# A change to a kernel

A Trainium2 kernel in Tile for eight cores. Each change is traced through the code before it is run; then its result is given, and at the end why.

## The inputs

From the reference program:

~~~python
kernel_name = 'mk_decoder_preln_d1_seqx_r4_62aa09'
~~~

The reference program's inputs, by name, type and shape, before any split over the cores:

~~~text
x: bfloat16 [16, 256, 512]
ctx_2048: bfloat16 [16, 256, 512]
L0_attn_w_down_q: bfloat16 [384, 512]
L0_attn_b_down_q: bfloat16 [384]
L0_attn_w_up_q: bfloat16 [512, 384]
L0_attn_b_up_q: bfloat16 [512]
L0_attn_w_down_kv: bfloat16 [128, 512]
L0_attn_b_down_kv: bfloat16 [128]
L0_attn_w_up_k: bfloat16 [512, 128]
L0_attn_b_up_k: bfloat16 [512]
L0_attn_w_up_v: bfloat16 [512, 128]
L0_attn_b_up_v: bfloat16 [512]
L0_attn_wq_r: bfloat16 [512, 384]
L0_attn_bq_r: bfloat16 [512]
L0_attn_wk_r: bfloat16 [512, 128]
L0_attn_bk_r: bfloat16 [512]
L0_attn_wo: bfloat16 [512, 512]
L0_attn_bo: bfloat16 [512]
L0_xattn_ssm_kernel: bfloat16 [32, 512]
L0_xattn_D: bfloat16 [32]
L0_ffn_router_w: bfloat16 [512, 16]
L0_ffn_gate_w: bfloat16 [16, 512, 192]
L0_ffn_up_w: bfloat16 [16, 512, 192]
L0_ffn_down_w: bfloat16 [16, 192, 512]
~~~

## The kernel

This version passes the check below.

~~~python
import numpy as np
from contextlib import ExitStack
import concourse.bass as bass
import concourse.tile as tile
from concourse import mybir
from concourse.libnrt import PhysicalAddress, logical_to_physical_core_id
from concourse.replica_groups import get_dma_mask_from_physical
F32 = mybir.dt.float32
F32R = mybir.dt.float32r
BF = mybir.dt.bfloat16
I32 = mybir.dt.int32
U32 = mybir.dt.uint32
AF = mybir.ActivationFunctionType
ALU = mybir.AluOpType
AX = mybir.AxisListType
P = 128
D = 512
NT = 4
NE = 16
FF = 192
SL = 64
def input_shard_spec():
    b = ("core_a", "core_b", "hbm")
    return {"x": (b, None, None), "ctx_2048": (b, None, None)}
def _rope_tables():
    exps = np.arange(0, 4, 2, dtype=np.float64)
    tn = (1.0 / (10000.0**exps / 512.0)).astype(np.float32)
    ang = np.outer(np.arange(256, dtype=np.float32), tn).astype(np.float32).astype(np.float64)
    cos, sin = np.cos(ang), np.sin(ang)
    tab = np.zeros((64, 256), np.float32)
    for f in range(4):
        i = f // 2
        tab[f] = cos[:, i] - 1.0
        tab[32 + f] = (-sin[:, i]) if f % 2 == 0 else sin[:, i]
    return tab
def kernel(tc, ins, outs):
    import ml_dtypes
    nc = tc.nc
    out = outs[0]
    PE, V, A, G, S = nc.tensor, nc.vector, nc.scalar, nc.gpsimd, nc.sync
    eye = np.eye(P, dtype=np.float32)
    sel = np.zeros((P, P), np.float32)
    psel = np.zeros((P, P), np.float32)
    for c in range(4):
        sel[c, c] = 1.0
        sel[32 + c, c] = 1.0
        psel[c, c] = 1.0
        psel[c ^ 1, 32 + c] = 1.0
    upper = np.triu(np.ones((P, P), np.float32), 1)
    s4 = np.zeros((P, 4), np.float32)
    for j in range(4):
        for g in range(4):
            s4[32 * j + g, g] = 1.0
    iota16 = np.tile(np.arange(NE, dtype=np.float32), (P, 1))
    slot = np.tile(np.repeat(np.arange(SL, dtype=np.float32) - 256.0, 4), (P, 1))
    cst = np.concatenate([eye, psel, sel, upper, s4, iota16, slot], axis=1)
    NC = cst.shape[1]
    cdram = nc.inline_tensor(np.ascontiguousarray(cst.astype(ml_dtypes.bfloat16)), name="consts")
    rdram = nc.inline_tensor(_rope_tables(), name="ropetab")
    kscr = nc.dram_tensor("kscr", [32, 640], BF)
    es = ExitStack()
    pc = es.enter_context(tc.tile_pool(name="pc", bufs=1))
    pw = es.enter_context(tc.tile_pool(name="pw", bufs=2))
    ar = es.enter_context(tc.tile_pool(name="arena", bufs=1))
    ph = {"es": None}
    def phase(nb, no=0):
        if ph["es"] is not None:
            ph["es"].close()
        e_ = ph["es"] = ExitStack()
        n = ph["n"] = ph.get("n", 0) + 1
        def pool(kind, bufs):
            return e_.enter_context(
                tc.tile_pool(name=f"{kind}{n}", bufs=bufs, space=bass.MemoryType.PSUM, reuse_waits="tile")
            )
        ph["pp"] = pool("pp", nb)
        if no:
            ph["o"] = pool("po", no)
    def bank(dt=F32, shape=(P, 512)):
        return ph["pp"].tile(list(shape), dt, name="bank", tag="bank")
    def obank():
        return ph["o"].tile([P, 512], F32, name="ob", tag="ob")
    phase(8)
    R1, R2, R3 = 0, 74 * 1024, 120 * 1024
    cur = {}
    def at(region, shape, dt, name, off=None, bufs=1):
        n = int(np.prod(shape[1:])) * mybir.dt.size(dt)
        if off is not None:
            cur[region] = off
        o = cur.get(region, 0)
        cur[region] = o + -(-n // 32) * 32 * bufs
        return ar.tile(list(shape), dt, name=name, tag=name, offset=region + o, bufs=bufs)
    A.preload_act_table_set("natural_log_exp_and_others")
    xb = pc.tile([P, NT, D], BF, name="xb")
    xv = ins["x"][:, :, :].rearrange("b (s p) d -> p (b s) d", p=P)
    S.dma_start(xb[:, 0:2, :], xv[:, 0:2, :])
    C = pc.tile([P, NC], BF, name="C")
    A.dma_start(C[:], cdram[:, :])
    S.dma_start(xb[:, 2:4, :], xv[:, 2:4, :])
    eyeB, pselB, selB, upB = C[:, 0:128], C[:, 128:256], C[:, 256:384], C[:, 384:512]
    W = {}
    def load_nat(name, rows, cols, region=R1):
        t = at(region, (P, rows // P, cols), BF, "n_" + name)
        S.dma_start(t[:], ins["L0_attn_" + name][:, :].rearrange("(r p) c -> p r c", p=P))
        W[name] = t
    load_nat("w_down_q", 384, 512)
    load_nat("w_down_kv", 128, 512)
    kn = at(R1, (32, 640), BF, "kn")
    G.memset(kn[:], 0.0)
    S.dma_start(kn[:, 127:639], ins["L0_xattn_ssm_kernel"][:, :])
    dn = pc.tile([32, 1], BF, name="dn")
    S.dma_start(dn[:], ins["L0_xattn_D"][:].rearrange("(p o) -> p o", o=1))
    cx = at(R1, (P, NT, D), BF, "cx")
    S.dma_start(cx[:], ins["ctx_2048"][:, :, :].rearrange("b (s p) d -> p (b s) d", p=P))
    bT = at(R1, (24, P), BF, "bT")
    r0 = 0
    for name, n in (("b_down_q", 3), ("b_down_kv", 1), ("b_up_q", 4), ("bq_r", 4), ("b_up_k", 4), ("bk_r", 4), ("b_up_v", 4)):
        S.dma_start(bT[r0 : r0 + n, :], ins["L0_attn_" + name][:].rearrange("(r p) -> r p", p=P))
        r0 += n
    load_nat("w_up_k", 512, 128)
    load_nat("wk_r", 512, 128)
    load_nat("w_up_q", 512, 384)
    load_nat("wq_r", 512, 384)
    tab = at(R1, (64, 256), F32, "tab")
    S.dma_start(tab[:], rdram[:, :])
    brow = at(R1, (1, D), BF, "brow")
    S.dma_start(brow[:], ins["L0_attn_bo"][:].rearrange("(o d) -> o d", o=1))
    load_nat("w_up_v", 512, 128)
    rwB = pc.tile([P, 4, NE], BF, name="rwB")
    S.dma_start(rwB[:], ins["L0_ffn_router_w"][:, :].rearrange("(k p) e -> p k e", p=P))
    load_nat("wo", 512, 512)
    epsT = pc.tile([P, 1], F32, name="epsT")
    V.memset(epsT[:], 1e-5)
    oneB = pc.tile([P, P], BF, name="oneB")
    V.memset(oneB[:], 1.0)
    eyeF = pc.tile([P, P], F32, name="eyeF")
    V.tensor_copy(eyeF[:], eyeB)
    io16 = pc.tile([P, NE], F32, name="io16")
    G.tensor_copy(io16[:], C[:, 516 : 516 + NE])
    slots = C[:, 516 + NE : 516 + NE + 4 * SL]
    selR = at(R1, (P, P), F32R, "selR")
    G.tensor_copy(selR[:], selB)
    seltR = at(R2, (P, 4, P), F32R, "seltR")
    for g in range(4):
        G.tensor_copy(seltR[:, g, :], C[:, 512 + g : 513 + g].to_broadcast([P, P]))
    rw = pc.tile([P, 4, NE], F32R, name="rw")
    G.tensor_copy(rw[:], rwB[:])
    nhalf = pc.tile([P, 1], F32, name="nhalf")
    V.memset(nhalf[:], -0.5)
    def ln_stats(src, pool=False):
        st = pw.tile([P, 6], F32, name="st", tag="st", bufs=4)
        V.bn_stats(st[:], src)
        mv = pw.tile([P, 2], F32, name="mv", tag="mv", bufs=4)
        V.bn_aggr(mv[:], st[:])
        rs = pw.tile([P, 2], F32, name="rs", tag="rs", bufs=4)
        if pool:
            G.tensor_scalar(rs[:, 1:2], mv[:, 1:2], 1e-5, None, op0=ALU.add)
            G.tensor_tensor(rs[:, 0:1], rs[:, 1:2], nhalf[:], op=ALU.pow)
            return mv[:, 0:1], rs[:, 0:1]
        A.activation(rs[:, 1:2], mv[:, 1:2], AF.Ln, bias=epsT[:, 0:1])
        A.activation(rs[:, 0:1], rs[:, 1:2], AF.Exp, scale=-0.5)
        return mv[:, 0:1], rs[:, 0:1]
    xnT = at(R1, (P, 4, 512), F32R, "xnT")
    mvs = pc.tile([P, NT, 2], F32, name="mvs")
    rss = pc.tile([P, 2, NT], F32, name="rss")
    for t0 in range(0, NT, 2):
        for t in range(t0, t0 + 2):
            st = pw.tile([P, 6], F32, name="st", tag="st", bufs=4)
            V.bn_stats(st[:], xb[:, t, :])
            V.bn_aggr(mvs[:, t, :], st[:])
        A.activation(rss[:, 1, t0 : t0 + 2], mvs[:, t0 : t0 + 2, 1], AF.Ln, bias=epsT[:, 0:1])
        A.activation(rss[:, 0, t0 : t0 + 2], rss[:, 1, t0 : t0 + 2], AF.Exp, scale=-0.5)
    for t in range(NT):
        mean, rstd = mvs[:, t, 0:1], rss[:, 0, t : t + 1]
        xn = at(R1, (P, D), F32, "xn", bufs=2) if t == 0 else ar.tile([P, D], F32, name="xn", tag="xn", bufs=2, offset=xn_off)
        if t == 0:
            xn_off = R1 + cur[R1] - 2 * 2048
        V.tensor_scalar(xn[:], xb[:, t, :], mean, rstd, op0=ALU.subtract, op1=ALU.mult)
        tp = bank()
        for k in range(4):
            PE.transpose(tp[:, 128 * k : 128 * k + 128], xn[:, 128 * k : 128 * k + 128], eyeF[:])
        A.copy(xnT[:, :, 128 * t : 128 * t + 128], tp[:].rearrange("p (k c) -> p k c", k=4))
    evi = [0]
    def evac(dst, src):
        evi[0] += 1
        if evi[0] % 2:
            V.tensor_copy(dst, src)
        else:
            A.copy(dst, src)
    def wtrans(names, cblks, rblks, dt, name, region=R1):
        T = at(region, (P, cblks, rblks * P), dt, name)
        for cb in range(cblks):
            b_ = bank()
            for r in range(rblks):
                for i, n in enumerate(names):
                    PE.matmul(
                        b_[:, P * r : P * r + P],
                        lhsT=W[n][:, r, P * cb : P * cb + P],
                        rhs=eyeB,
                        start=(i == 0),
                        stop=(i == len(names) - 1),
                    )
            evac(T[:, cb, :], b_[:, : rblks * P])
        return T
    def wrope(n, cblks, name):
        T = at(R1, (P, cblks, P), F32R, name)
        b_ = bank()
        for cb in range(cblks):
            PE.matmul(b_[:, P * cb : P * cb + P], lhsT=W[n][:, 0, P * cb : P * cb + P], rhs=pselB, start=True, stop=True)
        evac(T[:].rearrange("p a b -> p (a b)"), b_[:, : cblks * P])
        return T
    WdqT = wtrans(["w_down_q"], 4, 3, F32R, "WdqT")
    WdkvT = wtrans(["w_down_kv"], 4, 1, F32R, "WdkvT")
    bP = pc.tile([P, 24], F32, name="bP")
    b_ = bank()
    PE.matmul(b_[:, 0:24], lhsT=bT[:], rhs=C[0:24, 0:24], start=True, stop=True)
    V.tensor_copy(bP[:], b_[:, 0:24])
    bdq, bdkv = bP[:, 0:3], bP[:, 3:4]
    bq = pc.tile([P, 4], F32, name="bq")
    V.tensor_add(bq[:], bP[:, 4:8], bP[:, 8:12])
    bk = pc.tile([P, 4], F32, name="bk")
    V.tensor_add(bk[:], bP[:, 12:16], bP[:, 16:20])
    brB = pc.tile([P, 2], BF, name="brB")
    V.tensor_copy(brB[:, 0:1], bP[:, 8:9])
    V.tensor_copy(brB[:, 1:2], bP[:, 16:17])
    b_ = bank()
    PE.matmul(b_[:, 0:2], lhsT=pselB, rhs=brB[:], start=True, stop=True)
    rb = pc.tile([P, 2], F32, name="rb")
    V.tensor_copy(rb[:], b_[:, 0:2])
    V.tensor_add(kn[:, 127:128], kn[:, 127:128], dn[:])
    S.dma_start(kscr[:, :], kn[:])
    y = at(R3, (P, 4, 32, 2, 40), BF, "y")
    cw = at(R3, (P, 4, 32, 2, 12), BF, "cw")
    cr_off = cur[R1]
    cur[R1] += 2048
    for t in range(NT):
        b, hh = t // 2, t % 2
        cr = ar.tile([P, D], BF, name="cr", tag="cr", bufs=2, offset=R1 + cr_off)
        G.tensor_copy(cr[:], cx[:, t, ::-1])
        tb = bank(BF, (P, 4, 16, 8))
        for k in range(4):
            PE.transpose(
                tb[:, k, :, :].rearrange("p a b -> p (a b)"), cr[:, P * (3 - k) : P * (3 - k) + P], eyeB
            )
        A.copy(cw[:, :, 16 * hh : 16 * hh + 16, b, 0:8], tb[:])
        A.copy(cw[:, :, 16 * hh : 16 * hh + 16, b, 8:12], tb[:, :, :, 0:4])
    Toff = cur[R3]
    cur[R3] += 3 * 4096
    kvoff = cur[R3]
    cur[R3] += 3 * 5120
    conv_state = {}
    def conv_load(hq):
        T = ar.tile([P, 4, 512], BF, name="T", tag="T", bufs=3, offset=R3 + Toff)
        S.dma_start(T[:], bass.AP(kscr, 640 * 4 * hq, [[1, P], [640, 4], [1, 512]]))
        conv_state[("T", hq)] = T
    def conv_kv(ho, eng):
        kv = ar.tile([P, 4, 8, 2, 5, 8], BF, name="kv", tag="kv", bufs=3, offset=R3 + kvoff)
        c8 = cw[:, :, 8 * ho : 8 * ho + 8, :, :].rearrange("p m h b i -> p m (h b) i")
        for d in range(5):
            eng.tensor_mul(
                kv[:, :, :, :, d, :].rearrange("p m h b i -> p m (h b) i"), c8[:, :, :, 0:8], c8[:, :, :, d : d + 8]
            )
        conv_state[("kv", ho)] = kv
    def conv_head(h, use_act):
        T, kv = conv_state[("T", h // 4)], conv_state[("kv", h // 8)]
        b_ = bank(F32, (P, 4, 80))
        for d in range(4):
            PE.matmul(
                b_[:, d:4, :],
                lhsT=T[:, h % 4, P * d : P * d + P],
                rhs=kv[:, 0 : 4 - d, h % 8, :, :, :].rearrange("p m b d i -> p m (b d i)"),
                start=(d == 0),
                stop=(d == 3),
                skip_group_check=True,
            )
        dst = y[:, :, h, :, :].rearrange("p l b c -> p l (b c)")
        if use_act:
            A.copy(dst, b_[:])
        else:
            V.tensor_copy(dst, b_[:])
    ckT = at(R1, (P, 512), F32R, "ckT")
    b_ = bank()
    for k in range(4):
        PE.matmul(b_[:], lhsT=WdkvT[:, k, :], rhs=xnT[:, k, :], start=(k == 0), stop=(k == 3))
    A.activation(ckT[:], b_[:], AF.Identity, bias=bdkv[:, 0:1])
    cqT = at(R1, (P, 3, 512), F32R, "cqT")
    for m in range(3):
        b_ = bank()
        for k in range(4):
            PE.matmul(b_[:], lhsT=WdqT[:, k, P * m : P * m + P], rhs=xnT[:, k, :], start=(k == 0), stop=(k == 3))
        A.activation(cqT[:, m, :], b_[:], AF.Identity, bias=bdq[:, m : m + 1])
    for hq in range(3):
        conv_load(hq)
    conv_kv(0, V)
    conv_kv(1, G)
    WkT = wtrans(["w_up_k", "wk_r"], 1, 4, F32R, "WkT")
    WrkT = wrope("wk_r", 1, "WrkT")
    WqT = wtrans(["w_up_q", "wq_r"], 3, 4, F32R, "WqT")
    WrqT = wrope("wq_r", 3, "WrqT")
    WvT = wtrans(["w_up_v"], 1, 4, F32R, "WvT")
    rt = ar.tile([64, 2, 512], F32R, name="rt", tag="rt", offset=xn_off)
    def up(WT, WrT, src, nk, bias, rbc, ri, name):
        T = at(R2, (P, 4, 512), F32R, name)
        ab = bank()
        for k in range(nk):
            PE.matmul(ab[:], lhsT=WrT[:, k, :], rhs=src(k), start=(k == 0), stop=(k == nk - 1))
        for b in range(2):
            V.scalar_tensor_tensor(
                rt[:, ri, 256 * b : 256 * b + 256],
                ab[0:64, 256 * b : 256 * b + 256],
                rbc[0:64, :],
                tab[:],
                op0=ALU.add,
                op1=ALU.mult,
            )
        for g in (1, 2, 3, 0):
            b_ = bank()
            for k in range(nk):
                PE.matmul(
                    b_[:],
                    lhsT=WT[:, k, P * g : P * g + P],
                    rhs=src(k),
                    start=(k == 0),
                    stop=(k == nk - 1 and g > 0),
                )
            if g == 0:
                PE.matmul(b_[:], lhsT=selR[0:64, :], rhs=rt[:, ri, :], start=False, stop=True)
            A.activation(T[:, g, :], b_[:], AF.Identity, bias=bias[:, g : g + 1])
        return T
    kT = up(WkT, WrkT, lambda k: ckT[:], 1, bk, rb[:, 1:2], 0, "kT")
    qT = up(WqT, WrqT, lambda k: cqT[:, k, :], 3, bq, rb[:, 0:1], 1, "qT")
    vS = at(R2, (P, NT, D), BF, "vS")
    att_off = cur[R2]
    for t in range(NT):
        b_ = bank()
        PE.matmul(b_[:], lhsT=ckT[:, P * t : P * t + P], rhs=WvT[:, 0, :], start=True, stop=True)
        evac(vS[:, t, :], b_[:])
    cur[R2] = 38 * 1024
    woT = wtrans(["wo"], 4, 4, BF, "woT", region=R2)
    bvB = pc.tile([P, 4], BF, name="bvB")
    V.tensor_copy(bvB[:], bP[:, 20:24])
    b_ = bank()
    for g in range(4):
        PE.matmul(b_[0:1, :], lhsT=bvB[:, g : g + 1], rhs=woT[:, g, :], start=(g == 0), stop=(g == 3))
    crow = pc.tile([1, D], F32R, name="crow")
    V.tensor_add(crow[:], b_[0:1, :], brow[:])
    oneR = pc.tile([1, P], F32R, name="oneR")
    V.tensor_copy(oneR[:], oneB[0:1, :])
    x1 = pc.tile([P, NT, D], F32R, name="x1")
    eyeR = pc.tile([P, P], F32R, name="eyeR")
    G.tensor_copy(eyeR[:], eyeB)
    aT = at(R2, (P, 4, 512), BF, "aT")
    cur[R2] = att_off
    scale = 1.0 / np.sqrt(32.0)
    mx = at(R2, (P, 2, 2, P), F32, "mx")
    V.memset(mx[:], 0.0)
    nm = at(R2, (P, 512), F32R, "nm")
    pToff = R2 + cur[R2]
    cur[R2] += 3 * 4096
    def att_scores(b, g):
        sb = [bank() for j in range(4)]
        for qh in range(2):
            for j in range(4):
                PE.matmul(
                    sb[j][:, 256 * qh : 256 * qh + 256],
                    lhsT=qT[32 * j : 32 * j + 32, g, 256 * b + P * qh : 256 * b + P * qh + P],
                    rhs=kT[32 * j : 32 * j + 32, g, 256 * b : 256 * b + 256],
                    start=True,
                    stop=True,
                )
        for j in range(4):
            V.reduce_max(
                mx[:, b, :, 32 * j + g],
                sb[j][:].rearrange("p (q k) -> p q k", q=2),
                axis=AX.X,
            )
    def att_max(b):
        b_ = bank()
        for qh in range(2):
            PE.transpose(b_[:, P * qh : P * qh + P], mx[:, b, qh, :], eyeF[:])
        A.mul(nm[:, 256 * b : 256 * b + 256], b_[:, :256], -1.0)
    def att_exp(b, g):
        pT = ar.tile([P, 4, 2, 256], BF, name="pT", tag="pT", bufs=3, offset=pToff)
        sb = [bank() for j in range(4)]
        for kb in range(2):
            for j in range(4):
                PE.matmul(
                    sb[j][:, 256 * kb : 256 * kb + 256],
                    lhsT=kT[32 * j : 32 * j + 32, g, 256 * b + P * kb : 256 * b + P * kb + P],
                    rhs=qT[32 * j : 32 * j + 32, g, 256 * b : 256 * b + 256],
                    start=True,
                    stop=False,
                )
            for j in range(4):
                PE.matmul(
                    sb[j][:, 256 * kb : 256 * kb + 256],
                    lhsT=seltR[32 * j : 32 * j + 32, g, :],
                    rhs=nm[32 * j : 32 * j + 32, 256 * b : 256 * b + 256],
                    start=False,
                    stop=True,
                )
        for j in range(4):
            A.activation(
                pT[:, j, :, :].rearrange("p k q -> p (k q)"), sb[j][:], AF.Exp, scale=float(scale)
            )
        return pT
    def att_pv(b, g, pT):
        o_ = bank()
        for den in range(2):
            for kb in range(2):
                for j in range(4):
                    h = 4 * g + j
                    PE.matmul(
                        o_[32 * j : 32 * j + 32, 256 * den : 256 * den + 256],
                        lhsT=oneB[:, 0:32] if den else vS[:, 2 * b + kb, 32 * h : 32 * h + 32],
                        rhs=pT[:, j, kb, :],
                        start=(kb == 0),
                        stop=(kb == 1),
                    )
        rc = pw.tile([P, 256], F32, name="rc", tag="rc")
        A.activation(rc[:], o_[:, 256:512], AF.Ln)
        A.activation(rc[:], rc[:], AF.Exp, scale=-1.0)
        V.tensor_mul(aT[:, g, 256 * b : 256 * b + 256], o_[:, 0:256], rc[:])
    qw = pc.tile([P, 4, NT, 16, 12], BF, name="qw")
    st8 = {}
    def ln_apply(dst, src, mean, rstd):
        nb = pw.tile([P, 1], F32, name="nb", tag="nb", bufs=4)
        G.tensor_scalar(nb[:], mean, rstd, -1.0, op0=ALU.mult, op1=ALU.mult)
        A.activation(dst, src, AF.Identity, bias=nb[:, 0:1], scale=rstd)
    def stA(t):
        b_ = bank()
        for g in range(4):
            PE.matmul(b_[:], lhsT=aT[:, g, P * t : P * t + P], rhs=woT[:, g, :], start=(g == 0), stop=False)
        PE.matmul(b_[:], lhsT=oneR[:], rhs=crow[:], start=False, stop=False)
        PE.matmul(b_[:], lhsT=eyeB, rhs=xb[:, t, :], start=False, stop=True)
        mean, rstd = ln_stats(b_[:], t >= 2)
        A.copy(x1[:, t, :], b_[:])
        qx = pw.tile([P, D], BF, name="qx", tag="qx")
        if t < 2:
            V.tensor_scalar(qx[:], b_[:], mean, rstd, op0=ALU.subtract, op1=ALU.mult)
        else:
            ln_apply(qx[:], b_[:], mean, rstd)
        st8[t] = qx
    def stB(t):
        qx = st8[t]
        tb = bank(BF, (P, 4, 16, 8))
        for k in range(4):
            PE.transpose(tb[:, k, :, :].rearrange("p a b -> p (a b)"), qx[:, P * k : P * k + P], eyeB)
        A.copy(qw[:, :, t, :, 0:8], tb[:])
        A.copy(qw[:, :, t, :, 8:12], tb[:, :, :, 0:4])
    x2 = x1[:].bitcast(F32)
    def stC(t):
        b, hh = t // 2, t % 2
        hs = slice(16 * hh, 16 * hh + 16)
        pr = ar.tile([P, 8, 4, 16, 8], BF, name="pr", tag="pr", bufs=2, offset=R1 + 49152)
        yy = y[:, :, hs, b, :].rearrange("p l h (d i) -> p d l h i", d=5)
        q_ = qw[:, :, t, :, :]
        for d in range(5):
            V.tensor_mul(pr[:, d, :, :, :], yy[:, d], q_[:, :, :, d : d + 8])
        for d in range(1, 4):
            V.tensor_mul(pr[:, 4 + d, :, :, d:8], yy[:, d, :, :, 0 : 8 - d], q_[:, :, :, 0 : 8 - d])
            V.tensor_mul(pr[:, 4 + d, :, :, 0:d], yy[:, d, :, :, 8 - d : 8], q_[:, :, :, 8 - d : 8])
        st8[t] = pr
    def stD(t):
        pr = st8[t]
        b_ = st8[t] = bank()
        for i in range(8):
            for lb in range(4):
                PE.matmul(
                    b_[:, P * lb : P * lb + P],
                    lhsT=pr[:, i, lb, :, :].rearrange("p h i -> p (h i)"),
                    rhs=eyeB,
                    start=(i == 0 and lb == 0),
                    stop=False,
                    skip_group_check=True,
                )
        PE.matmul(b_[:], lhsT=eyeR[:], rhs=x1[:, t, :], start=False, stop=True, skip_group_check=True)
    masks = pc.tile([P, NT, NE], BF, name="masks")
    fT_ = {}
    fB, pms, wsel, selT, selW = {}, {}, {}, {}, {}
    def stE(t):
        b_ = st8[t]
        mean, rstd = ln_stats(b_[:], True)
        A.copy(x2[:, t, :], b_[:])
        f = ar.tile([P, D], F32, name="f", tag="f", bufs=2, offset=R3 + Toff)
        ln_apply(f[:], b_[:], mean, rstd)
        fB[t] = pc.tile([P, D], BF, name=f"fB{t}")
        G.tensor_copy(fB[t][:], f[:])
        st8[t] = f
    def stF(t):
        f = st8[t]
        tp = bank()
        for k in range(4):
            PE.transpose(tp[:, P * k : P * k + P], f[:, P * k : P * k + P], eyeF[:])
        fT = ar.tile([P, 4, P], F32R, name="fT", tag="fT", bufs=2, offset=R3 + Toff + 4096)
        A.copy(fT[:], tp[:].rearrange("p (k c) -> p k c", k=4))
        fT_[t] = fT
        lg = bank(F32, (P, NE))
        for k in range(4):
            PE.matmul(lg[:], lhsT=fT[:, k, :], rhs=rw[:, k, :], start=(k == 0), stop=(k == 3))
        L = lg
        m8 = pw.tile([P, 8], F32, name="m8", tag="m8")
        i8 = pw.tile([P, 8], U32, name="i8", tag="i8")
        V.max(m8[:], L[:])
        V.max_index(i8[:], m8[:], L[:])
        i2 = pw.tile([P, 2], F32, name="i2", tag="i2")
        V.tensor_copy(i2[:], i8[:, 0:2])
        oh = pw.tile([P, 2, NE], F32, name="oh", tag="oh")
        V.tensor_tensor(
            oh[:],
            io16[:].rearrange("p (o e) -> p o e", o=1).to_broadcast([P, 2, NE]),
            i2[:].rearrange("p (k o) -> p k o", o=1).to_broadcast([P, 2, NE]),
            op=ALU.is_equal,
        )
        V.tensor_add(masks[:, t, :], oh[:, 0, :], oh[:, 1, :])
        dz = pw.tile([P, 2], F32, name="dz", tag="dz")
        G.tensor_sub(dz[:, 0:1], m8[:, 0:1], m8[:, 1:2])
        st8[t] = (oh, dz)
    def stW(t):
        oh, dz = st8[t]
        A.activation(dz[:, 1:2], dz[:, 0:1], AF.Tanh, scale=0.5)
        wt = pw.tile([P, 2], F32, name="wt", tag="wt")
        G.tensor_scalar(wt[:, 0:1], dz[:, 1:2], 0.5, 0.5, op0=ALU.mult, op1=ALU.add)
        G.tensor_scalar(wt[:, 1:2], dz[:, 1:2], -0.5, 0.5, op0=ALU.mult, op1=ALU.add)
        ju = pw.tile([P, 2, NE], F32, name="ju", tag="ju")
        G.tensor_mul(ju[:], oh[:], wt[:].rearrange("p (k o) -> p k o", o=1).to_broadcast([P, 2, NE]))
        wsel[t] = pc.tile([P, NE], BF, name=f"wsel{t}")
        G.tensor_add(wsel[t][:], ju[:, 0, :], ju[:, 1, :])
    def stG(t):
        po = bank(F32, (P, NE))
        t0 = t - t % 2
        if t % 2:
            PE.matmul(po[:], lhsT=oneB[:], rhs=masks[:, t0, :], start=True, stop=False)
        PE.matmul(po[:], lhsT=upB, rhs=masks[:, t, :], start=(t == t0), stop=True)
        pms[t] = pc.tile([P, NE], BF, name=f"pm{t}")
        V.scalar_tensor_tensor(pms[t][:], masks[:, t, :], -256.0, po[:], op0=ALU.mult, op1=ALU.add)
        selT[t] = select(ar.tile([P, 4, SL, 4], BF, name="selT", tag="selT", bufs=4, offset=R1 + 65536), pms[t], slots)
    def over_c(v):
        return v.rearrange("p (i o e) -> p i o e", i=4, o=1).to_broadcast([P, 4, SL, 4])
    def select(dst, pm, slots_):
        V.tensor_tensor(
            dst[:],
            over_c(pm[:]),
            slots_.rearrange("p (o c e) -> p o c e", o=1, e=4).to_broadcast([P, 4, SL, 4]),
            op=ALU.is_equal,
        )
        return dst
    def weigh(dst, sel_, t):
        G.tensor_mul(
            dst[:],
            sel_[:].rearrange("p i c e -> p i e c"),
            wsel[t][:].rearrange("p (i e o) -> p i e o", i=4, o=1).to_broadcast([P, 4, 4, SL]),
        )
        return dst
    def stH(t):
        selW[t] = weigh(
            ar.tile([P, 4, 4, SL], BF, name="selW", tag="selW", bufs=4, offset=R2 + 38 * 1024), selT[t], t
        )
    gu = at(R1, (P, 2, NE, 4 * FF), BF, "gu", off=0)
    def load_gu(e4):
        es_ = slice(2 * e4, 2 * e4 + 2)
        S.dma_start(gu[:, 0, es_, :], ins["L0_ffn_gate_w"][es_, :, :].rearrange("e (p k) f -> p e (k f)", k=4))
        S.dma_start(gu[:, 1, es_, :], ins["L0_ffn_up_w"][es_, :, :].rearrange("e (p k) f -> p e (k f)", k=4))
    conv_kv(2, V)
    nh = [0]
    def conv(*eng):
        for e_ in eng:
            h = nh[0]
            nh[0] += 1
            conv_head(h, e_ == "a")
            if h == 7:
                conv_kv(3, G)
            if h % 4 == 3 and h < 20:
                conv_load(3 + h // 4)
    pTs = {}
    for g in range(4):
        att_scores(0, g)
        conv(*"aaa")
    conv(*"aaaa")
    att_max(0)
    for g in range(4):
        pTs[g] = att_exp(0, g)
        conv(*"a")
        if g:
            att_pv(0, g - 1, pTs[g - 1])
        conv(*"d")
        att_scores(1, g)
        conv(*"a")
        load_gu(2 * g)
        load_gu(2 * g + 1)
    att_pv(0, 3, pTs[3])
    conv(*"ad")
    att_max(1)
    conv(*"ad")
    pTs[0] = att_exp(1, 0)
    stA(0)
    pTs[1] = att_exp(1, 1)
    att_pv(1, 0, pTs[0])
    stA(1)
    stB(0)
    pTs[2] = att_exp(1, 2)
    att_pv(1, 1, pTs[1])
    stC(0)
    stB(1)
    pTs[3] = att_exp(1, 3)
    att_pv(1, 2, pTs[2])
    stD(0)
    stC(1)
    att_pv(1, 3, pTs[3])
    stE(0)
    stD(1)
    stA(2)
    stE(1)
    phase(6, 2)
    stF(0)
    stA(3)
    stF(1)
    stG(0)
    stG(1)
    wz = pw.tile([P, 1], F32, name="wz", bufs=1)
    A.activation(wz[:], fT_[1][:, 3, 0:1].bitcast(F32), AF.Silu)
    stW(0)
    stW(1)
    dw = at(R2, (96, NE, 2 * D), BF, "dw", off=0)
    for e2 in range(8):
        es_ = slice(2 * e2, 2 * e2 + 2)
        S.dma_start(dw[:, es_, :], ins["L0_ffn_down_w"][es_, :, :].rearrange("e (p k) f -> p e (k f)", k=2))
    eoff = [R3 + kvoff, R1 + 49152]
    class Quad:
        offs = {}
        def __init__(self, b, i, sel_, wsel_, extra=False):
            self.b, self.i, self.sel, self.wsel, self.x = b, i, sel_, wsel_, extra
            self.iq = bass.ds(i, 1) if extra else slice(i, i + 1)
            self.gu, self.dw, self.e0 = gu, dw, 4 * i
            if extra:
                self.e0 = 0
                self.gu = ar.tile([P, 2, 4, 4 * FF], BF, name="x_gu", tag="x_gu", offset=R3)
                self.dw = ar.tile([96, 4, 2 * D], BF, name="x_dw", tag="x_dw", offset=R3 + 12288)
                for g in range(2):
                    V.tensor_copy(self.gu[:, g, :, :], gu[:, g, bass.ds(i * 4, 4), :])
                V.tensor_copy(self.dw[:], dw[:, bass.ds(i * 4, 4), :])
        def et(self, shape, dt, name, bufs):
            if self.x:
                name, bufs = "x_" + name, 1
            if name not in self.offs:
                n = int(np.prod(shape[1:])) * mybir.dt.size(dt)
                self.offs[name] = eoff[self.x]
                eoff[self.x] += -(-n // 32) * 32 * bufs
            return ar.tile(list(shape), dt, name=name, tag=name, bufs=bufs, offset=self.offs[name])
        def stage1(self):
            self.xT = self.et((P, 4, 4, SL), BF, "xT", 4)
            for kk in range(2):
                xb_ = bank(F32, (P, 2, 4 * SL))
                for k in range(2):
                    for t in range(2):
                        PE.matmul(
                            xb_[:, k, :],
                            lhsT=fB[2 * self.b + t][:, 2 * kk + k : D : 4],
                            rhs=self.sel[t][:, self.iq, :, :].rearrange("p o c e -> p (o c e)"),
                            start=(t == 0),
                            stop=(t == 1),
                        )
                (A.copy if kk or not self.b else V.tensor_copy)(
                    self.xT[:, 2 * kk : 2 * kk + 2, :, :], xb_[:].rearrange("p k (c e) -> p k e c", e=4)
                )
        def stage2(self):
            self.hh = self.et((P, 2, FF), BF, "hh_", 2)
            gbs = [bank(F32, (P, 2, FF)) for h in range(2)]
            for h in range(2):
                for k in range(4):
                    for j in range(2):
                        PE.matmul(
                            gbs[h][SL * j : SL * j + SL, :, :],
                            lhsT=self.xT[:, k, 2 * h + j, :],
                            rhs=self.gu[:, :, self.e0 + 2 * h + j, FF * k : FF * k + FF],
                            start=(k == 0),
                            stop=(k == 3),
                        )
            for h in range(2):
                sg = self.et((P, FF), F32, "sg", 2)
                A.activation(sg[:], gbs[h][:, 0, :], AF.Silu)
                V.tensor_mul(self.hh[:, h, :], gbs[h][:, 1, :], sg[:])
        def stage3(self):
            tb = bank(BF, (P, 2, 2, 2, P))
            for h in range(2):
                for t in range(2):
                    PE.transpose(
                        tb[:, 1, h, t, :],
                        self.wsel[t][:, self.iq, 2 * h : 2 * h + 2, :].rearrange("p o e c -> p (o e c)"),
                        eyeB,
                    )
            for h in range(2):
                for k in range(2):
                    PE.transpose(tb[0:96, 0, h, k, :], self.hh[:, h, k:FF:2], eyeB)
            self.hT = self.et((96, 2, 2, P), BF, "hT", 4)
            self.sR = self.et((P, 2, 2, P), BF, "sR", 4)
            V.tensor_copy(self.hT[:], tb[0:96, 0])
            V.tensor_copy(self.sR[:], tb[:, 1])
        def stage4(self):
            obs = [bank() for h in range(2)]
            for h in range(2):
                for k in range(2):
                    for j in range(2):
                        PE.matmul(
                            obs[h][SL * j : SL * j + SL, :],
                            lhsT=self.hT[:, h, k, SL * j : SL * j + SL],
                            rhs=self.dw[:, self.e0 + 2 * h + j, D * k : D * k + D],
                            start=(k == 0),
                            stop=(k == 1),
                        )
            self.eo = self.et((P, 2, D), BF, "eo", 2)
            for h in range(2):
                A.copy(self.eo[:, h, :], obs[h][:])
        def stage5(self, ob, first, last):
            for h in range(2):
                for t in range(2):
                    PE.matmul(
                        ob[t][:],
                        lhsT=self.sR[:, h, t, :],
                        rhs=self.eo[:, h, :],
                        start=(first and h == 0),
                        stop=(last and h == 1),
                    )
        def stage4h(self, c):
            ob = bank(F32, (P, 2, D // 2))
            for h in range(2):
                for k in range(2):
                    for j in range(2):
                        o_ = D * k + c * (D // 2)
                        PE.matmul(
                            ob[SL * j : SL * j + SL, h, :],
                            lhsT=self.hT[:, h, k, SL * j : SL * j + SL],
                            rhs=dw[:, 4 * self.i + 2 * h + j, o_ : o_ + D // 2],
                            start=(k == 0),
                            stop=(k == 1),
                        )
            self.eo = self.et((P, 2, D // 2), BF, "eoh", 4)
            A.copy(self.eo[:], ob[:])
        def stage5h(self, ob, first, last):
            for h in range(2):
                for t in range(2):
                    PE.matmul(
                        ob[:, t, :],
                        lhsT=self.sR[:, h, t, :],
                        rhs=self.eo[:, h, :],
                        start=(first and h == 0 and t == 0),
                        stop=(last and h == 1),
                        skip_group_check=True,
                    )
    Quad.offs["eo"] = Quad.offs["eoh"] = R1 + 49152
    Quad.offs["sR"] = R1 + 49152 + 4096
    eoff[1] += 8192
    NQ = NE // 4
    X = {}
    obs_ = {}
    def experts(b, lo, hi):
        if b not in X:
            X[b] = [Quad(b, i, (selT[2 * b], selT[2 * b + 1]), (selW[2 * b], selW[2 * b + 1])) for i in range(NQ)]
        for i in range(lo, hi):
            if 0 <= i + 4 < NQ:
                X[b][i + 4].stage1()
            if 0 <= i + 3 < NQ:
                X[b][i + 3].stage2()
            if 0 <= i + 2 < NQ:
                X[b][i + 2].stage3()
            if b:
                continue
            if 0 <= i + 1 < NQ:
                X[b][i + 1].stage4()
            if i >= 0:
                if i == 0:
                    obs_[b] = [obank(), obank()]
                X[b][i].stage5(obs_[b], i == 0, i == NQ - 1)
    stH(0)
    stH(1)
    experts(0, -4, -3)
    stB(2)
    stB(3)
    experts(0, -3, -2)
    stC(2)
    experts(0, -2, -1)
    stD(2)
    stC(3)
    experts(0, -1, 0)
    stE(2)
    stD(3)
    stE(3)
    stF(2)
    experts(0, 0, 1)
    stF(3)
    stG(2)
    experts(0, 1, 2)
    stG(3)
    stW(2)
    stW(3)
    stH(2)
    stH(3)
    po = bank(F32, (P, 2, NE))
    for tt in range(NT):
        PE.matmul(po[:, tt // 2, :], lhsT=oneB[:], rhs=masks[:, tt, :], start=(tt % 2 == 0), stop=(tt % 2 == 1))
    cmax = pc.tile([P, 1], F32, name="cmax")
    V.reduce_max(cmax[:], po[:], axis=AX.XY)
    cmi = pc.tile([P, 1], I32, name="cmi")
    V.tensor_copy(cmi[:], cmax[:])
    experts(0, 2, 3)
    experts(1, -4, -3)
    experts(0, 3, NQ)
    experts(1, -3, -2)
    cnt = nc.values_load(cmi[0:1, 0:1], min_val=0, max_val=256)
    with tc.If(cnt > SL):
        sl_ = pc.tile([P, 4 * SL], BF, name="sl_")
        V.tensor_copy(sl_[:], slots)
        with tc.For_i(0, 256 - SL, SL):
            V.tensor_scalar(sl_[:], sl_[:], float(SL), None, op0=ALU.add)
            for b in range(2):
                sel_, wsel_ = [], []
                for t in range(2):
                    o_ = R3 + Toff + 2048 * t
                    sel_.append(
                        select(ar.tile([P, 4, SL, 4], BF, name=f"x_s{t}", tag=f"x_s{t}", offset=o_), pms[2 * b + t], sl_[:])
                    )
                    o_ += 4096
                    wsel_.append(
                        weigh(ar.tile([P, 4, 4, SL], BF, name=f"x_w{t}", tag=f"x_w{t}", offset=o_), sel_[t], 2 * b + t)
                    )
                with tc.For_i(0, NQ, 1) as i:
                    ex = Quad(b, i, sel_, wsel_, True)
                    ex.stage1()
                    ex.stage2()
                    ex.stage3()
                    ex.stage4()
                    ob = [bank(), bank()]
                    ex.stage5(ob, True, True)
                    for t in range(2):
                        V.tensor_add(x2[:, 2 * b + t, :], x2[:, 2 * b + t, :], ob[t][:])
    mine = [at(R3, (P, 2, 2, D // 2), BF, f"mine{b}", off=(16 + 2 * b) * 1024) for b in range(2)]
    every = [
        at(R3, (P, 8, 2, D // 2), BF, f"every{t}", off=(0, 8, 20, 28)[t] * 1024) for t in range(NT)
    ]
    ov = out[:, :, :].rearrange("(r b) (s p) (c d) -> p b s c r d", b=2, p=P, c=2)
    def ovq(q):
        if q < 2:
            return ov[:, 0, q, :, :, :].rearrange("p c r d -> p r c d")
        return ov[:, 1, :, q - 2, :, :].rearrange("p s r d -> p r s d")
    with tc.collective(
        replica_groups=[list(range(8))], shared_outs=[e_[:] for e_ in every], sems=NT
    ) as cc:
        def exchange(send, recv, first=False):
            for arm in tc.SwitchCoreId([mybir.EngineType.Pool, mybir.EngineType.SP], n=128):
                r = arm.logical % 8
                root = PhysicalAddress.from_phys(
                    logical_to_physical_core_id(arm.logical - r, arm.node_id_4), node_id=arm.node_id_4
                )
                if r:
                    mask = get_dma_mask_from_physical(arm.pa.phys, root.phys)
                    for t in send:
                        cc.remote_dma(
                            every[t][:, r, :, :],
                            mine[t // 2][:, t % 2, :, :],
                            remote_sem=cc.sems[t],
                            pid=root.pnc,
                            routing_id=root.rid,
                            dma_engine_mask=mask,
                        )
                else:
                    if first:
                        cc.wait_entry_barrier(synchronizes=[e_[:] for e_ in every])
                    total = 0
                    for o in range(1, 8):
                        ph = logical_to_physical_core_id(arm.logical + o, arm.node_id_4)
                        total += bin(get_dma_mask_from_physical(ph, root.phys)).count("1")
                    for t in send:
                        S.dma_start(ovq(t)[:, 0, :, :], mine[t // 2][:, t % 2, :, :])
                    for t in recv:
                        cc.wait_inc(cc.sems[t], total, acquire=[every[t][:]])
                        if t < 2:
                            S.dma_start(ovq(t)[:, 1:8, :, :], every[t][:, 1:8, :, :])
                        else:
                            for c in range(2):
                                S.dma_start(ovq(t)[:, 1:8, c, :], every[t][:, 1:8, c, :])
        for t in range(2):
            V.tensor_add(
                mine[0][:, t, :, :].rearrange("p c d -> p (c d)"), obs_[0][t][:], x2[:, t, :]
            )
        exchange((0, 1), (0, 1), first=True)
        experts(1, -2, 1)
        Q = X[1]
        x2v = x2[:, 2:4, :].rearrange("p t (c d) -> p c t d", c=2)
        half = [None, None]
        def s4(c, i):
            Q[i].stage4h(c)
        def s5(c, i):
            if i == 0:
                half[c] = ph["o"].tile([P, 2, D // 2], F32, name="obh", tag="ob")
            Q[i].stage5h(half[c], i == 0, i == NQ - 1)
        def done(c):
            V.tensor_add(mine[1][:, c, :, :], half[c][:], x2v[:, c])
            exchange((2 + c,), (2 + c,))
        s4(0, 0)
        experts(1, 1, 2)
        s4(0, 1)
        s5(0, 0)
        s4(0, 2)
        s5(0, 1)
        s4(0, 3)
        s5(0, 2)
        s4(1, 0)
        s5(0, 3)
        done(0)
        s4(1, 1)
        s5(1, 0)
        s4(1, 2)
        s5(1, 1)
        s4(1, 3)
        s5(1, 2)
        s5(1, 3)
        done(1)
    ph["es"].close()
    es.close()
~~~

## The check

Each version is built for the chip and then run in the instruction-level simulator with its race detector on. The run must end, and the outputs must be finite and agree with the reference within bounds. A version can fail by a data race, a semaphore race, a deadlock, NaN or inf, wrong values, a read of memory that it has not written, or a refusal by the build. The simulator fills memory that was never written with NaN and refuses most reads of bytes that still belong to an earlier tile. Tile gives a tile its slot at its first write; tiles of one tag take their slots in the order in which the code first writes them, while other ready work may be reordered; a deadlock over slots is found when the kernel is built. The race detector takes semaphore waits and drains, with what follows from them, as order. Queue order serves between TensorE's matmuls and transposes, except in the row-tile case below; on another engine it does not order a compute instruction's write after an earlier compute instruction's read, whatever the distance. It also counts as data races, when nothing orders them, two engines on one PSUM bank and 32-partition quadrant, reads included; two matmuls from different row tiles of one tiling mode into one bank and quadrant; and two Pool instructions in which different Q7 cores both read or both write the same 16 partitions, the cores being counted from each operand's start partition. A wait on an engine's compute instruction covers its earlier compute instructions. Most reads of SBUF or PSUM bytes last written under another tensor's name are refused, padding included.

## Change 1, to the kernel above

~~~diff
--- before.py
+++ after.py
@@ -432,21 +432,19 @@
             PE.matmul(b_[:], lhsT=aT[:, g, P * t : P * t + P], rhs=woT[:, g, :], start=(g == 0), stop=False)
         PE.matmul(b_[:], lhsT=oneR[:], rhs=crow[:], start=False, stop=False)
         PE.matmul(b_[:], lhsT=eyeB, rhs=xb[:, t, :], start=False, stop=True)
-        mean, rstd = ln_stats(b_[:], t >= 2)
-        A.copy(x1[:, t, :], b_[:])
+        mean, rstd = ln_stats(b_[:], True)
         qx = pw.tile([P, D], BF, name="qx", tag="qx")
-        if t < 2:
-            V.tensor_scalar(qx[:], b_[:], mean, rstd, op0=ALU.subtract, op1=ALU.mult)
-        else:
-            ln_apply(qx[:], b_[:], mean, rstd)
+        V.tensor_scalar(qx[:], b_[:], mean, rstd, op0=ALU.subtract, op1=ALU.mult)
+        (A.copy if t >= 2 else V.tensor_copy)(x1[:, t, :], b_[:])
         st8[t] = qx
     def stB(t):
         qx = st8[t]
         tb = bank(BF, (P, 4, 16, 8))
         for k in range(4):
             PE.transpose(tb[:, k, :, :].rearrange("p a b -> p (a b)"), qx[:, P * k : P * k + P], eyeB)
-        A.copy(qw[:, :, t, :, 0:8], tb[:])
-        A.copy(qw[:, :, t, :, 8:12], tb[:, :, :, 0:4])
+        cp = A.copy if t >= 2 else V.tensor_copy
+        cp(qw[:, :, t, :, 0:8], tb[:])
+        cp(qw[:, :, t, :, 8:12], tb[:, :, :, 0:4])
     x2 = x1[:].bitcast(F32)
     def stC(t):
         b, hh = t // 2, t % 2
@@ -475,25 +473,29 @@
                 )
         PE.matmul(b_[:], lhsT=eyeR[:], rhs=x1[:, t, :], start=False, stop=True, skip_group_check=True)
     masks = pc.tile([P, NT, NE], BF, name="masks")
-    fT_ = {}
     fB, pms, wsel, selT, selW = {}, {}, {}, {}, {}
     def stE(t):
         b_ = st8[t]
         mean, rstd = ln_stats(b_[:], True)
-        A.copy(x2[:, t, :], b_[:])
         f = ar.tile([P, D], F32, name="f", tag="f", bufs=2, offset=R3 + Toff)
-        ln_apply(f[:], b_[:], mean, rstd)
         fB[t] = pc.tile([P, D], BF, name=f"fB{t}")
-        G.tensor_copy(fB[t][:], f[:])
-        st8[t] = f
+        if t < 2:
+            V.tensor_scalar(f[:], b_[:], mean, rstd, op0=ALU.subtract, op1=ALU.mult)
+        else:
+            ln_apply(f[:], b_[:], mean, rstd)
+        st8[t] = (f, b_)
     def stF(t):
-        f = st8[t]
+        f, b_ = st8[t]
         tp = bank()
         for k in range(4):
             PE.transpose(tp[:, P * k : P * k + P], f[:, P * k : P * k + P], eyeF[:])
         fT = ar.tile([P, 4, P], F32R, name="fT", tag="fT", bufs=2, offset=R3 + Toff + 4096)
         A.copy(fT[:], tp[:].rearrange("p (k c) -> p k c", k=4))
-        fT_[t] = fT
+        (A.copy if t < 2 else G.tensor_copy)(fB[t][:], f[:])
+        A.copy(x2[:, t, :], b_[:])
+        st8[t] = fT
+    def stL(t):
+        fT = st8[t]
         lg = bank(F32, (P, NE))
         for k in range(4):
             PE.matmul(lg[:], lhsT=fT[:, k, :], rhs=rw[:, k, :], start=(k == 0), stop=(k == 3))
@@ -574,50 +576,49 @@
     pTs = {}
     for g in range(4):
         att_scores(0, g)
-        conv(*"aaa")
+        conv(*"aaaa")
     conv(*"aaaa")
     att_max(0)
     for g in range(4):
         pTs[g] = att_exp(0, g)
         conv(*"a")
+        att_scores(1, g)
         if g:
             att_pv(0, g - 1, pTs[g - 1])
-        conv(*"d")
-        att_scores(1, g)
-        conv(*"a")
         load_gu(2 * g)
         load_gu(2 * g + 1)
     att_pv(0, 3, pTs[3])
-    conv(*"ad")
+    conv(*"aaaa")
     att_max(1)
-    conv(*"ad")
+    conv(*"adad")
     pTs[0] = att_exp(1, 0)
     stA(0)
     pTs[1] = att_exp(1, 1)
     att_pv(1, 0, pTs[0])
+    pTs[2] = att_exp(1, 2)
     stA(1)
     stB(0)
-    pTs[2] = att_exp(1, 2)
+    stC(0)
     att_pv(1, 1, pTs[1])
-    stC(0)
+    pTs[3] = att_exp(1, 3)
     stB(1)
-    pTs[3] = att_exp(1, 3)
+    stD(0)
     att_pv(1, 2, pTs[2])
-    stD(0)
     stC(1)
     att_pv(1, 3, pTs[3])
+    wz = pw.tile([P, 1], F32, name="wz", bufs=1)
+    A.activation(wz[:], aT[:, 3, 256:257], AF.Silu)
     stE(0)
     stD(1)
+    stF(0)
+    stE(1)
     stA(2)
-    stE(1)
-    phase(6, 2)
-    stF(0)
+    stL(0)
+    stF(1)
     stA(3)
-    stF(1)
+    stL(1)
     stG(0)
     stG(1)
-    wz = pw.tile([P, 1], F32, name="wz", bufs=1)
-    A.activation(wz[:], fT_[1][:, 3, 0:1].bitcast(F32), AF.Silu)
     stW(0)
     stW(1)
     dw = at(R2, (96, NE, 2 * D), BF, "dw", off=0)
@@ -772,6 +773,7 @@
                 X[b][i].stage5(obs_[b], i == 0, i == NQ - 1)
     stH(0)
     stH(1)
+    phase(6, 2)
     experts(0, -4, -3)
     stB(2)
     stB(3)
@@ -785,8 +787,10 @@
     stD(3)
     stE(3)
     stF(2)
+    stF(3)
+    stL(2)
     experts(0, 0, 1)
-    stF(3)
+    stL(3)
     stG(2)
     experts(0, 1, 2)
     stG(3)
~~~

### Trace

1. The diff, in order.
 - stA: `ln_stats(b_[:], True)` for all t. `qx` comes from `V.tensor_scalar` for all t. The x1 copy comes after it, on V for t<2.
 - stB: the two `qw` copies go to V for t<2.
 - stE/stF/stL: the x2 copy and the fB write move from stE to stF, and f for t<2 comes from V. `st8` carries `(f, b_)`, then `fT`. The logits part becomes stL. `fT_` is gone.
 - Schedule: conv strings, `att_scores(1, g)` against `att_pv(0, g-1)`, and the order of the B/C/D/E/F/A/L steps change. `wz` reads aT.
 - `phase(6, 2)` moves behind stH(1). stF(3) and stL(2) come before `experts(0, 0, 1)`, and stL(3) after it.

2. stA operands. With `pool=True`, GpSimd runs `G.tensor_scalar(rs[:, 1:2], mv[:, 1:2], ...)` and the pow with `nhalf`. Does GpSimd meet PSUM? In `ln_stats`, `b_` is read only by `V.bn_stats`; mv, rs and nhalf are SBUF, and nhalf is memset early. The V tensor_scalar has one PSUM tensor input and two fp32 [P,1] scalars. `V.tensor_copy(x1...)` writes F32R in SBUF, a dtype that V already writes for `oneR` and `crow`. It closes.

3. Bank sharing. In stA(2) and stA(3), V reads `b_` for statistics and for qx, and A copies x1 from the same bank. In stF, A reads the D bank that V read in stE. The Trainium skill counts two engines reading one bank and quadrant together as a collision. Each of these accesses names the same pool tile, and Tile serialises same-bank pairs of different engines within a tensor, so none overlaps.

4. stB shapes. `qw[:, :, t, :, 0:8]` is [128,4,16,8] and tb is [128,4,16,8]; the second copy is [128,4,16,4] on both sides. VectorE may read bf16 from PSUM at element-aligned addresses, and the destination is SBUF. Columns 0:8 and 8:12 are all written before stC reads `d : d + 8`, at most 4:12.

5. The `st8` chain by hand for t=0: A gives qx, B reads qx, C gives pr, D gives a bank, E gives (f, bank), F unpacks the pair and gives fT, L reads fT and gives (oh, dz), W reads that. Order for t=1: A1, B1, C1, D1, E1, F1, L1, W1. For t=2 and 3 every B, C, D, E, F, L, W appears once in order. stA(2) and stA(3) touch only their own keys. `wz` no longer uses `fT_`, and no other use of that name remains.

6. fB ownership. fB[t] is allocated in stE but first written in stF. First readers: `experts(0, -4, -3)` stage1 reads fB[0], fB[1], after F0 and F1. `experts(1, -4, -3)` reads fB[2], fB[3], after F2 and F3. The G copy serves t>=2 from SBUF f; the A copy serves t<2. Written under the same name before each read.

7. x2 against x1. They are one tile through bitcast. stD(t) reads `x1[:, t, :]` in its last matmul; the x2 write in stF(t) depends on that bank, so it cannot precede the read. Later readers are the `mine` adds and the overflow loop, both after F3.

8. Conv counts. Old: 12+4+12+2+2=32. New: 16+4+4+4+4=32. Loads occur at h=3,7,11,15,19 for T 3..7; head 12 needs T3, loaded after h=3. kv: three slots hold 0,1,2; kv3 is written at h=7, when kv0 has had its last head. Head 24 uses kv3. stC(0) follows all 32 heads, so y rows 0..15 exist.

9. Attention order. Does `att_scores(1, g)` before `att_pv(0, g-1)` trap slots? Exp holds 4 banks, scores 4, pv 1, against 8; exp banks leave through ACT into pT, scores through V. pT has 3 slots: at exp(1,3), pT of (1,0) is freed by att_pv(1,0), written in earlier order. At exp(0,3), pT(0,0) was consumed by att_pv(0,0) in trip 1. `att_max(1)` follows all four score rounds of batch 1. No release depends on a later bank.

10. D banks held longer. Is there a slot cycle? In the first phase D0 lives until x2 in F0, D1 until F1, with 8 banks: tp, lg and A2's bank fit beside them. In the second phase, D2 precedes `experts(0, -1, 0)`, which writes xb_ twice, gbs twice, tb and obs twice in 6 banks. The D2 readers (bn_stats, f, x2 copy) need only D2 and the small SBUF tiles, not tp or any later bank, and the others of the six leave by their own copies. D2 and D3 together leave four for pairs of two. The old phase change before F0 is no longer needed by any tile.

11. Phase boundary. Tiles of the 8-bank pool still read after the move? D0, D1 end in F0, F1; lg ends in L1's `V.max_index`; po ends in stG(1); stA(2), stA(3) end in their own copies. stB(2) takes the new pool. `obank()` is first called in `experts(0, 0, 1)`, after `phase(6, 2)` has created `ph["o"]`. All references fall on the right side.

12. `wz` reads `aT[:, 3, 256:257]`. Written by `att_pv(1, 3)`, columns 256:512 of g=3, just above. selW at R2+38K overlaps woT and aT (38K..46K), but its first write is stH(0), after stA(3), the last aT reader, and after wz. wz is not read.

13. Small rings and arena. f has 2 slots: f(2) needs F0's reads done. fT has 2: fT(2) needs L0; fT(3) needs L1. qx has 2: qx(2) needs B0. m8, oh and dz have 2, with W0 and W1 before L2. pr has 2: pr(2) needs D0. pr occupies R1+49152..65536, beyond gu's 49152 bytes, and selT starts at 65536. f lies over T; E0 is after the last conv head. All earlier than the waiters in program order.

14. Weighing. The riskiest new access is the x2 copy in stF from a D bank held across more bank allocations. It is closed by its dependence on D alone, and by the same-tile tracking on both bank and x1. Every moved write still precedes its first reader, and counts, shapes and engines check out. The forecast is a pass; the remainder is slot order under the scheduler.

Verdict before the run: it passes the check (chance of passing: 88 in 100).

### Result

The version passed the check.

## Why change 1 passed

A near version deadlocked:

~~~text
concourse.bass_interp.DeadlockException: Deadlock detected!
Tile bank_2150 (needed by I-2108, BassTileConditionalBlock from kernel.py::807) is waiting for a slot of tag 'bank' (without tag= or offset=, a tile's tag is its name) of pool 'pp1' (bufs=8); only 2 of that tag's slots are held (by bank_1921, bank_1922), but this control-flow block can't start until as many are free as its body uses.
If the tiles on a line above must be live at the same time, raise bufs= for their tag or give some of them another tag.
[cut]
~~~

From that version to this one (the hunks that bear on the fault; 6 others are left out):

~~~diff
--- before.py
+++ after.py
@@ -79,5 +79,5 @@
         return ph["pp"].tile(list(shape), dt, name="bank", tag="bank")
     def obank():
-        return bank()
+        return ph["o"].tile([P, 512], F32, name="ob", tag="ob")
     phase(8)
     R1, R2, R3 = 0, 74 * 1024, 120 * 1024
@@ -771,4 +774,5 @@
     stH(0)
     stH(1)
+    phase(6, 2)
     experts(0, -4, -3)
     stB(2)
@@ -889,5 +895,5 @@
         def s5(c, i):
             if i == 0:
-                half[c] = bank(F32, (P, 2, D // 2))
+                half[c] = ph["o"].tile([P, 2, D // 2], F32, name="obh", tag="ob")
             Q[i].stage5h(half[c], i == 0, i == NQ - 1)
         def done(c):
~~~

The easiest place to break is slot supply at the overflow block. As the message puts it, this control-flow block can't start until as many slots of the tag are free as its body uses. Inside `with tc.If(cnt > SL):` the extra `Quad` takes `bank()` for its stages, and `ob = [bank(), bank()]` besides.

Across that block `obs_[0]` is live: its two accumulators are first written in `experts(0, 0, 1)` and read only after the block, by `obs_[0][t][:], x2[:, t, :]`. In the near version `obank()` was `return bank()`, in one pool `pp1` of 8. The message says that two slots, bank_1921 and bank_1922, are held and that the block still waits. `obs_[0]` is the only pair of such tiles that is written before the block and read after it. Six of the eight slots were then free, so the body must use more than six; one pass of its innermost loop alone writes nine `bank` tiles, so it presumably uses every slot of its pool, and none may be held when it starts. Nothing before the block releases them, so the build finds a deadlock.

Here `obank()` returns `ph["o"].tile([P, 512], F32, name="ob", tag="ob")`, and `phase(6, 2)` gives that tag its own pool of two. The accumulators hold no `bank` slot, and the block draws on a pool of six. The half accumulators use the same tag after the `mine` adds.

Moving `phase(6, 2)` behind `stH(1)` is safe: stF, stL and stG of blocks 0 and 1 are done with their banks, and `obank()` is first called later.

On a chip. No chip run of this version is shown, and a pass in the simulator leaves that open.

The trace in hindsight. The forecast was right. Step 11 came nearest the deciding point: `obank()` called after the pool exists. No step weighed the `If` block's demand for free slots, which is what the near version's message shows; step 10 spoke only of straight-line code.

The count in step 10 holds: at i=-1, i+4 is 3 and NQ is 4, so `stage1` runs too, and `experts(0, -1, 0)` writes seven banks.

Step 9 holds as well: `att_pv(1, 0, pTs[0])` precedes `att_exp(1, 3)`, which takes the slot of the pT of (1, 0).

The result settles the slot doubts of steps 9, 10 and 14.

To carry over. When a change moves a pool boundary or an accumulator's tag, count the slots of each tag still held across every control-flow block against what its body needs, because Tile starts the block only when that many are free.
